# A change to a kernel

A Trainium2 kernel in Tile for eight cores. Each change is traced through the code before it is run; then its result is given, and at the end why.

## The reference

~~~python
import numpy as np
import jax
import jax.numpy as jnp
def _softmax(x, axis=-1):
    return jax.nn.softmax(x, axis=axis)
def _gelu(x):
    return jax.nn.gelu(x, approximate=True)
def _silu(x):
    return jax.nn.silu(x)
def _sigmoid(x):
    return jax.nn.sigmoid(x)
def _layernorm(x, axis=-1, eps=1e-05):
    m = jnp.mean(x, axis=axis, keepdims=True)
    v = jnp.var(x, axis=axis, keepdims=True)
    return (x - m) / jnp.sqrt(v + eps)
def _scatter_add(tgt, idx, src, axis=0):
    return tgt.at[idx].add(src)
def _segment_sum(src, seg, n):
    return jax.ops.segment_sum(src, seg, n)
kernel_name = 'mk_conv_preact_d1_conv_nhwc384_r2_fe2ccc'
def setup_float32(seed: int=0):
    np.random.seed(seed)
    _w = jnp.asarray
    def _rec_inputs():
        import jax
        import jax.numpy as jnp
        _gk = jax.random.key(0)
        x = -0.0001204 + 0.9999 * jax.random.normal(jax.random.fold_in(_gk, 1), (8, 56, 88, 192), jnp.float32)
        return x
    x = _rec_inputs()
    def _L0_conv_setup():
        import jax, jax.numpy as jnp
        import numpy as np
        WH, WW = (7, 11)
        NUM_HEADS = 8
        key = jax.random.key(0)
        ks = jax.random.split(key, 5)
        B, H, W, C = (8, 56, 88, 192)
        x = jax.random.normal(ks[0], (B, H, W, C), dtype=jnp.float32)
        s = 1.0 / np.sqrt(C)
        qkv_w = jax.random.normal(ks[1], (C, 3 * C), dtype=jnp.float32) * s
        qkv_b = jax.random.normal(ks[2], (3 * C,), dtype=jnp.float32) * 0.02
        proj_w = jax.random.normal(ks[3], (C, C), dtype=jnp.float32) * s
        proj_b = jax.random.normal(ks[4], (C,), dtype=jnp.float32) * 0.02
        return {'x': x, 'qkv_w': qkv_w, 'qkv_b': qkv_b, 'proj_w': proj_w, 'proj_b': proj_b}
    _L0_conv_all = _L0_conv_setup()
    _L0_conv_in = {k: v for k, v in _L0_conv_all.items() if k in ('qkv_w', 'qkv_b', 'proj_w', 'proj_b')}
    del _L0_conv_all
    return {'x': x, 'L0_conv_qkv_w': _L0_conv_in['qkv_w'], 'L0_conv_qkv_b': _L0_conv_in['qkv_b'], 'L0_conv_proj_w': _L0_conv_in['proj_w'], 'L0_conv_proj_b': _L0_conv_in['proj_b']}
def reference_float32(x, L0_conv_qkv_w, L0_conv_qkv_b, L0_conv_proj_w, L0_conv_proj_b):
    import jax
    import jax.numpy as jnp
    def _L0_conv_ref(x, qkv_w, qkv_b, proj_w, proj_b):
        import jax, jax.numpy as jnp
        import numpy as np
        WH, WW = (7, 11)
        NUM_HEADS = 8
        B, H, W, C = x.shape
        Wh, Ww = (WH, WW)
        nh = NUM_HEADS
        hd = C // nh
        pad_h = (Wh - H % Wh) % Wh
        pad_w = (Ww - W % Ww) % Ww
        xp = jnp.pad(x, ((0, 0), (0, pad_h), (0, pad_w), (0, 0)))
        Hp, Wp = (xp.shape[1], xp.shape[2])
        nH, nW = (Hp // Wh, Wp // Ww)
        xw = xp.reshape(B, nH, Wh, nW, Ww, C).transpose(0, 1, 3, 2, 4, 5)
        Bnw = B * nH * nW
        N = Wh * Ww
        xw = xw.reshape(Bnw, N, C)
        qkv = xw @ qkv_w + qkv_b
        q, k, v = jnp.split(qkv, 3, axis=-1)
        q = q.reshape(Bnw, N, nh, hd).transpose(0, 2, 1, 3)
        k = k.reshape(Bnw, N, nh, hd).transpose(0, 2, 1, 3)
        v = v.reshape(Bnw, N, nh, hd).transpose(0, 2, 1, 3)
        attn = jnp.einsum('bhnd,bhmd->bhnm', q, k) / jnp.sqrt(jnp.float32(hd)).astype(q.dtype)
        attn = jax.nn.softmax(attn, axis=-1)
        out = jnp.einsum('bhnm,bhmd->bhnd', attn, v)
        out = out.transpose(0, 2, 1, 3).reshape(Bnw, N, C)
        out = out @ proj_w + proj_b
        out = out.reshape(B, nH, nW, Wh, Ww, C).transpose(0, 1, 3, 2, 4, 5).reshape(B, Hp, Wp, C)
        if pad_h or pad_w:
            out = out[:, :H, :W, :]
        return out
    def _gn(v, G=32, eps=1e-05):
        B_, H_, W_, C_ = v.shape
        g = v.reshape(B_, H_, W_, G, C_ // G)
        m = jnp.mean(g, axis=(1, 2, 4), keepdims=True)
        s = jnp.var(g, axis=(1, 2, 4), keepdims=True)
        return ((g - m) / jnp.sqrt(s + eps)).reshape(v.shape)
    def _ln_c(v, eps=1e-06):
        m = jnp.mean(v, axis=-1, keepdims=True)
        s = jnp.var(v, axis=-1, keepdims=True)
        return (v - m) / jnp.sqrt(s + eps)
    def _ln_t(v, eps=1e-05):
        m = jnp.mean(v, axis=-1, keepdims=True)
        s = jnp.var(v, axis=-1, keepdims=True)
        return (v - m) / jnp.sqrt(s + eps)
    def _to_tokens(v):
        B_, H_, W_, C_ = v.shape
        return v.reshape(B_, H_ * W_, C_)
    def _from_tokens(t, like):
        return t.reshape(like.shape)
    x = x + _L0_conv_ref(_gn(x), L0_conv_qkv_w, L0_conv_qkv_b, L0_conv_proj_w, L0_conv_proj_b)
    return x
_drawn_inputs = setup_float32
def setup_float32(seed=0):
    import zlib
    import numpy as np
    out = dict(_drawn_inputs(seed))
    spreads = {}
    factors = {'L0_conv_qkv_b': 2.72, 'L0_conv_proj_b': 2.989}
    for name, (base, spread) in spreads.items():
        noise = np.random.default_rng([zlib.crc32(name.encode()), seed]).standard_normal(out[name].shape)
        drawn = base * np.exp(spread * noise) if base else spread * noise
        out[name] = jnp.asarray(drawn.astype(out[name].dtype))
    for name, factor in factors.items():
        out[name] = (out[name] * factor).astype(out[name].dtype)
    return out
def setup_inputs():
    return {k: jnp.asarray(v).astype(jnp.bfloat16) for k, v in setup_float32(0).items()}
def reference(**inputs):
    out = reference_float32(**{k: v.astype(jnp.float32) for k, v in inputs.items()})
    return jax.tree.map(lambda v: v.astype(jnp.bfloat16), out)
~~~

## The kernel

This version passes the check below.

~~~python
import contextlib
import math
import concourse.bass as bass
import concourse.tile as tile
from concourse import mybir
from concourse.libnrt import (
    PhysicalAddress,
    get_dma_mask_from_physical,
    logical_to_physical_core_id,
)
F32 = mybir.dt.float32
BF = mybir.dt.bfloat16
I16 = mybir.dt.int16
ALU = mybir.AluOpType
ACTF = mybir.ActivationFunctionType
ENG = mybir.EngineType
H, W, C = 56, 88, 192
T = H * W
NU = 20
UP = [128] * 16 + [108, 128, 128, 52]
OFF = [2 * sum(UP[:u]) for u in range(NU)]
NH, HD = 8, 24
WT = 77
SCALE = 1.0 / math.sqrt(HD)
EPS = 1e-5
RANGE = 60
GROUPS = [(w0, min(3, 64 - w0)) for w0 in range(0, 64, 3)]
KC = 96
UNITS_DONE = [2, 4, 7, 9, 12, 14, 17, 20]
def input_shard_spec():
    return {}
LOADS = [(0, 2), (2, 6), (6, 10), (10, 14), (14, 16), (16, 17), (17, 19), (19, 20)]
def load_image(nc, xn, xi):
    for u0, u1 in LOADS:
        p = UP[u0]
        nc.sync.dma_start(
            out=xn[0:p, u0:u1, :],
            in_=xi[OFF[u0] : OFF[u0] + 2 * p * (u1 - u0), :].rearrange(
                "(u p j) c -> p u (j c)", p=p, j=2),
        )
def kernel(tc, ins, outs):
    nc = tc.nc
    x = ins["x"]
    xf = x[:, :, :, :].flatten().rearrange("(i t c) -> i t c", c=C, t=T)
    qkv_w, qkv_b = ins["L0_conv_qkv_w"], ins["L0_conv_qkv_b"]
    proj_w, proj_b = ins["L0_conv_proj_w"], ins["L0_conv_proj_b"]
    outf = outs[0][:, :, :, :].flatten().rearrange("(i t c) -> i t c", c=C, t=T)
    with tc.sbuf_pool(name="const", bufs=1) as cp:
        xn = cp.tile([128, NU, 2 * C], BF, name="xn")
        recv = cp.tile([128, 7, NU, 2 * C], BF, name="recv")
        xT = cp.tile([128, 2, T], BF, name="xT")
        outT = xT
        nc.scalar.preload_act_table_set("natural_log_exp_and_others")
        flags = cp.tile([128, 8, 2], I16, name="flags")
        mm = cp.tile([128, 2], I16, name="mm")
        rmax = cp.tile([128, 2, 3 * WT], I16, name="rmax")
        rmin = cp.tile([128, 2, 3 * WT], I16, name="rmin")
        shift = cp.tile([128, 1], F32, name="shift")
        nc.gpsimd.memset(shift[:], -64 * math.log(2.0))
        nc.gpsimd.memset(flags[:], 127 << 7)
        nc.gpsimd.memset(rmax[:], 127 << 7)
        nc.gpsimd.memset(rmin[:], 127 << 7)
        for arm in tc.SwitchCoreId([ENG.SP], n=128):
            load_image(nc, xn, xf[arm.logical % 8])
        wt = cp.tile([KC, 2, 3 * C], BF, name="wt")
        nc.sync.dma_start(out=wt[:], in_=qkv_w[:, :].rearrange("(k p) n -> p k n", p=KC))
        ones = cp.tile([128, 128], BF, name="ones")
        ident = cp.tile([128, 128], BF, name="ident")
        mg = cp.tile([128, 2, 16, 6], F32, name="mg")
        nc.vector.memset(ones[:], 1.0)
        nc.vector.memset(mg[:], 1.0 / (6 * T))
        nc.gpsimd.affine_select(
            out=ident[:], in_=ones[:], pattern=[[1, 128]], compare_op=ALU.is_equal,
            fill=0.0, base=0, channel_multiplier=-1,
        )
        for k in range(2):
            nc.gpsimd.affine_select(
                out=mg[:, k], in_=mg[:, k], pattern=[[-6, 16], [0, 6]], compare_op=ALU.is_ge,
                fill=0.0, base=-32 * k, channel_multiplier=1,
            )
            nc.gpsimd.affine_select(
                out=mg[:, k], in_=mg[:, k], pattern=[[6, 16], [0, 6]], compare_op=ALU.is_ge,
                fill=0.0, base=5 + 32 * k, channel_multiplier=-1,
            )
        xw = cp.tile([128, 2, 64 * WT], BF, name="xw")
        nc.scalar.copy(
            out=xw[KC:128, 1, :], in_=ones[KC:128, 0:1].to_broadcast([128 - KC, 64 * WT]))
        two_ones = 1 + 16256 / 2**23
        nc.vector.memset(xw[KC:128, 0, :].bitcast(F32), two_ones)
        wqk = cp.tile([128, 2, 16, 32], BF, name="wqk")
        wv = cp.tile([128, 2, C], BF, name="wv")
        nc.vector.memset(wqk[:], 0.0)
        nc.vector.memset(wv[:], 0.0)
        NV = 3
        vts = []
        for i in range(NV):
            v = cp.tile([WT, 3, NH, 32], BF, name=f"v{i}")
            nc.gpsimd.memset(v[:], 0.0)
            nc.gpsimd.memset(v[:, :, :, HD : HD + 1], 1.0)
            vts.append(v)
        st = cp.tile([128, 2, 2], F32, name="st")
        brow = cp.tile([128, 8, 32], BF, name="brow")
        brv = cp.tile([128, C], BF, name="brv")
        nc.vector.memset(brow[:], 0.0)
        wpp = cp.tile([128, 2, C], BF, name="wpp")
        nc.vector.memset(wpp[:], 0.0)
        qb = qkv_b[:].rearrange("(o n) -> o n", o=1)
        nc.gpsimd.dma_start(
            out=brow[KC : KC + 1, :, 0:HD], in_=qb[:, 0:C].rearrange("o (h d) -> o h d", d=HD)
        )
        nc.gpsimd.dma_start(out=brv[KC : KC + 1, :], in_=qb[:, 2 * C :])
        for h in range(NH):
            nc.sync.dma_start(
                out=wpp[32 * (h % 4) : 32 * (h % 4) + HD, h // 4, :],
                in_=proj_w[HD * h : HD * h + HD, :],
            )
        nc.sync.dma_start(
            out=wpp[HD : HD + 1, 0, :], in_=proj_b[:].rearrange("(o n) -> o n", o=1)
        )
        junk = cp.tile([128, 2, KC], F32, name="junk")
        musq = cp.tile([KC, 2], F32, name="musq")
        var = cp.tile([KC, 2], F32, name="var")
        lnv = cp.tile([KC, 2], F32, name="lnv")
        rstd = cp.tile([KC, 2], F32, name="rstd")
        muh = cp.tile([KC, 2, 2], BF, name="muh")
        def moments(bank, extra_bank):
            g = [bank()[:, 0:KC], bank()[:, 0:KC]]
            sm = [bank()[:, 0:1], extra_bank()[:, 0:1]]
            two = xT[:, 0, 0 : 16 * C].rearrange("p (u c) -> p u c", c=C)
            four = xT[:, 1, 0 : 8 * C].rearrange("p (i c) -> p i c", c=C)
            def sums(rows, **fl):
                for k in range(2):
                    nc.tensor.matmul(
                        sm[k], lhsT=rows[:, 64 * k : 64 * k + 128], rhs=ones[0 : rows.shape[0], 0:1],
                        **fl)
            pending = []
            for u0, u1 in LOADS:
                p = UP[u0]
                for u in range(u0, u1):
                    for j in range(2):
                        for k in range(2):
                            xs = xn[0:p, u, j * C + 64 * k : j * C + 64 * k + 128]
                            nc.tensor.matmul(
                                g[k], lhsT=xs, rhs=xs[:, 32 * k : 32 * k + KC],
                                start=u == 0 and j == 0, stop=u == NU - 1 and j == 1)
                for i in pending:
                    sums(four[:, i], start=i == 0, stop=False)
                pending = []
                if p == 128 and u1 <= 16:
                    nc.vector.tensor_tensor(
                        out=two[:, u0:u1], in0=xn[:, u0:u1, 0:C], in1=xn[:, u0:u1, C:], op=ALU.add)
                    nc.vector.tensor_tensor(
                        out=four[:, u0 // 2 : u1 // 2], in0=two[:, u0:u1:2],
                        in1=two[:, u0 + 1 : u1 : 2], op=ALU.add)
                    pending = range(u0 // 2, u1 // 2)
                else:
                    for u in range(u0, u1):
                        for j in range(2):
                            sums(xn[0:p, u, j * C : j * C + C], start=False,
                                 stop=u == NU - 1 and j == 1)
            return g, sm
        def normalize_weights(bank, g, sm, between=lambda step: None):
            between("moments")
            pe = bank()[0:KC, 0:4].rearrange("p (k t) -> p k t", t=2)
            for k in range(2):
                nc.scalar.copy(out=st[:, k, 0:1], in_=sm[k])
            for k in range(2):
                nc.vector.scalar_tensor_tensor(
                    out=junk[:, k], in0=g[k], scalar=1.0,
                    in1=ident[:, 32 * k : 32 * k + KC], op0=ALU.mult, op1=ALU.mult,
                    accum_out=st[:, k, 1:2])
                nc.tensor.matmul(
                    pe[:, k, :], lhsT=mg[:, k].rearrange("p g c -> p (g c)"), rhs=st[:, k, :],
                    start=True, stop=True)
            between("sums")
            mu = pe[:, :, 0]
            nc.scalar.activation(out=musq[:], in_=mu, func=ACTF.Square)
            between("groups")
            nc.vector.tensor_tensor(out=var[:], in0=pe[:, :, 1], in1=musq[:], op=ALU.subtract)
            nc.vector.tensor_scalar(
                out=var[:], in0=var[:], scalar1=0.0, scalar2=EPS, op0=ALU.max, op1=ALU.add)
            nc.scalar.activation(out=lnv[:], in_=var[:], func=ACTF.Ln)
            nc.scalar.activation(out=rstd[:], in_=lnv[:], func=ACTF.Exp, scale=-0.5)
            nc.vector.tensor_scalar(
                out=muh[:, :, 0], in0=mu, scalar1=-1.0, scalar2=None, op0=ALU.mult)
            nc.vector.scalar_tensor_tensor(
                out=muh[:, :, 1], in0=mu, scalar=-1.0, in1=muh[:, :, 0],
                op0=ALU.mult, op1=ALU.subtract)
            between("std")
            def hd(ap):
                return ap.rearrange("p (h d) -> p h d", d=HD)
            nc.vector.tensor_scalar(
                out=wqk[0:KC, 0, :, 0:HD], in0=hd(wt[:, 0, 0 : 2 * C]),
                scalar1=rstd[:, 0:1], scalar2=None, op0=ALU.mult)
            nc.vector.tensor_scalar(
                out=wqk[0:KC, 1, :, 0:HD], in0=hd(wt[:, 1, 0 : 2 * C]),
                scalar1=rstd[:, 1:2], scalar2=None, op0=ALU.mult)
            for k in range(2):
                nc.vector.tensor_scalar(
                    out=wv[0:KC, k, :], in0=wt[:, k, 2 * C :],
                    scalar1=rstd[:, k : k + 1], scalar2=None, op0=ALU.mult)
            between("weights")
            for wsc, nb, bsrc, k0 in ((wqk, 256, brow[:].rearrange("o h d -> o (h d)"), 0),
                                      (wv, C, brv[:], 1)):
                row = bank()
                w2d = [
                    (wsc[:, k].rearrange("p h d -> p (h d)") if k0 == 0 else wsc[:, k])[:, 0:nb]
                    for k in range(2)
                ]
                orow = row[KC : KC + 1, 0:nb]
                for k in range(2):
                    for hl in range(2):
                        nc.tensor.matmul(
                            orow, lhsT=muh[:, k, hl : hl + 1], rhs=w2d[k][0:KC],
                            start=k == 0 and hl == 0, stop=k == 1 and hl == 1)
                nc.vector.tensor_tensor(
                    out=w2d[1][KC : KC + 1], in0=orow, in1=bsrc[KC : KC + 1], op=ALU.add)
                if k0 == 0:
                    between("q bias")
        with (
            tc.psum_pool(name="psN", bufs=1) as psN,
            tc.psum_pool(name="psM", bufs=3) as psM,
            tc.sbuf_pool(name="work", bufs=2) as wk,
            contextlib.ExitStack() as sps,
        ):
            def bank():
                return psM.tile([128, 512], F32, name="item")
            warm = bank()
            for _ in range(26):
                nc.tensor.matmul(warm[:, 0:128], lhsT=ones[:], rhs=ones[:], start=True, stop=True)
            xTv = xT[:].rearrange("c k (b r w q) -> c k b w r q", b=8, r=7, w=8)
            xwv = xw[:].rearrange("c k (b w r q) -> c k b w r q", b=8, r=7, w=8)
            pts = {}
            copied = [0, 0]
            def trans(pair, h0, h1, tile_):
                pt = tile_[0:KC, 0 : 512 * (h1 - h0)].rearrange(
                    "c (h j t) -> c h j t", h=h1 - h0, j=2)
                pts[pair, h0] = pt
                for half in range(h0, h1):
                    o = 0
                    for u in (2 * pair, 2 * pair + 1):
                        n = UP[u]
                        for j in range(2):
                            xs = xn[0:n, u, j * C + KC * half : j * C + KC * half + KC]
                            nc.tensor.transpose(
                                pt[:, half - h0, j, o : o + n], xs, ident[0:n, 0:n])
                        o += n
            def evac(pair, h0, h1, *cpys):
                end = OFF[2 * pair + 1] + 2 * UP[2 * pair + 1]
                n = (end - OFF[2 * pair]) // 2
                pt = pts.pop((pair, h0))
                for half in range(h0, h1):
                    cpys[half - h0](
                        out=xT[0:KC, half, OFF[2 * pair] : end].rearrange("c (t j) -> c j t", j=2),
                        in_=pt[:, half - h0, :, 0:n])
                    window_order(half, end)
            def window_order(half, end):
                while copied[half] < 8 and 616 * (copied[half] + 1) <= end:
                    b = copied[half]
                    for w0, w1 in ((0, 3), (3, 8)) if b == 0 else ((0, 8),):
                        nc.gpsimd.tensor_copy(
                            out=xwv[0:KC, half, b, w0:w1], in_=xTv[0:KC, half, b, w0:w1])
                    copied[half] += 1
            oTw = outT[:].rearrange("c k (b r w q) -> c k b w r q", b=8, r=7, w=8)
            groups = GROUPS
            NG = len(groups)
            events = []
            qks, Ps, dens, nums, lnds, pssd, todo = {}, {}, {}, {}, {}, {}, []
            def stage_qk(g, ts=(0, 1), cpy=nc.vector.tensor_copy):
                w0, nw = groups[g]
                n = nw * WT
                if g not in qks:
                    qks[g] = wk.tile([128, 2, 2, 3 * WT], BF, name="qk")
                qk = qks[g]
                tok = slice(w0 * WT, (w0 + nw) * WT)
                for t in ts:
                    pi = psM.tile([128, 2, 256], F32, name="item")
                    for a in range(2):
                        for k in range(2):
                            h0 = 8 * t + 4 * a
                            nc.tensor.matmul(
                                pi[:, a, 0:n],
                                lhsT=wqk[:, k, h0 : h0 + 4, :].rearrange("p h d -> p (h d)"),
                                rhs=xw[:, k, tok], start=k == 0, stop=k == 1)
                    cpy(out=qk[:, t, :, 0:n], in_=pi[:, :, 0:n])
            def stage_v(g, i0, ni, cpy=nc.scalar.copy):
                w0, nw = groups[g]
                ni = min(ni, nw - i0)
                if ni <= 0:
                    return None
                vt = vts[g % NV]
                pi = psM.tile([128, 2, 256], F32, name="item")
                for i in range(ni):
                    w = w0 + i0 + i
                    for k in range(2):
                        nc.tensor.matmul(
                            pi[0:WT, i, 0:C], lhsT=xw[:, k, w * WT : (w + 1) * WT],
                            rhs=wv[:, k, :], start=k == 0, stop=k == 1)
                dst = vt[:, i0 : i0 + ni, :, 0:HD]
                src = pi[0:WT, 0:ni, 0:C].rearrange("p i (h d) -> p i h d", d=HD)
                if i0 == 0:
                    nc.vector.tensor_copy(out=dst, in_=src)
                    return None
                return lambda: cpy(out=dst, in_=src)
            def stage_s(g):
                w0, nw = groups[g]
                qk = qks.pop(g)
                pss = pssd[g] = [psS.tile([128, 2, 512], F32, name="S") for _ in range(2)]
                for a in range(2):
                    for w in range(nw):
                        ws = slice(w * WT, w * WT + WT)
                        o = (a * nw + w) * WT
                        for j in range(4):
                            rs = slice(32 * j, 32 * j + HD)
                            nc.tensor.matmul(
                                pss[j // 2][0:WT, j % 2, o : o + WT],
                                lhsT=qk[rs, 1, a, ws], rhs=qk[rs, 0, a, ws],
                                start=True, stop=True)
            def stage_exp(g):
                n2 = 2 * groups[g][1] * WT
                P = Ps[g] = wk.tile([WT, 4, 6 * WT], BF, name="P")
                pss = pssd.pop(g)
                for jj in range(2):
                    nc.scalar.activation(
                        out=P[:, 2 * jj : 2 * jj + 2, 0:n2], in_=pss[jj][0:WT, :, 0:n2],
                        func=ACTF.Exp, scale=SCALE)
            def stage_den(g):
                n2 = 2 * groups[g][1] * WT
                if g < NG - 1:
                    dens[g] = psM.tile([128, 512], F32, name="item")
                else:
                    last = psS.tile([128, 2, 512], F32, name="S")
                    nums[g], dens[g] = last[:, 0], last[:, 1]
                for j in range(4):
                    nc.tensor.matmul(
                        dens[g][32 * j : 32 * j + 32, 0:n2], lhsT=ones[0:WT, 0:32],
                        rhs=Ps[g][:, j, 0:n2], start=True, stop=True)
            def stage_num(g):
                w0, nw = groups[g]
                P = Ps.pop(g)
                vt = vts[g % NV]
                if g not in nums:
                    nums[g] = psN.tile([128, 512], F32, name="num")
                for a in range(2):
                    for w in range(nw):
                        o = (a * nw + w) * WT
                        for j in range(4):
                            nc.tensor.matmul(
                                nums[g][32 * j : 32 * j + 32, o : o + WT],
                                lhsT=vt[:, w, 4 * a + j, :], rhs=P[:, j, o : o + WT],
                                start=True, stop=True)
            def stage_ln(g):
                n2 = 2 * groups[g][1] * WT
                lnds[g] = wk.tile([128, 2 * 3 * WT], F32, name="lnd")
                nc.scalar.activation(
                    out=lnds[g][:, 0:n2], in_=dens.pop(g)[:, 0:n2], func=ACTF.Ln,
                    scale=2.0**-64)
            def stage_rexp(g):
                w0, nw = groups[g]
                nc.scalar.activation(
                    out=xw[:, :, w0 * WT : (w0 + nw) * WT],
                    in_=lnds.pop(g)[:, 0 : 2 * nw * WT].rearrange("p (a n) -> p a n", a=2),
                    func=ACTF.Exp, scale=-1.0, bias=shift[:])
            def stage_mult(g):
                w0, nw = groups[g]
                num, rcp = nums.pop(g), xw[:, :, w0 * WT : (w0 + nw) * WT]
                n = nw * WT
                for b in range(w0 // 8, (w0 + nw - 1) // 8 + 1):
                    i0, i1 = max(w0, 8 * b) - w0, min(w0 + nw, 8 * b + 8) - w0
                    cols = slice(i0 * WT, i1 * WT)
                    for a in range(2):
                        nc.vector.tensor_tensor(
                            out=oTw[:, a, b, w0 + i0 - 8 * b : w0 + i1 - 8 * b],
                            in0=num[:, a * n : a * n + n][:, cols].rearrange(
                                "p (w r q) -> p w r q", r=7, q=11),
                            in1=rcp[:, a, cols].rearrange("p (w r q) -> p w r q", r=7, q=11),
                            op=ALU.mult)
                    if w0 + i1 == 8 * b + 8:
                        todo.extend(range(0 if b == 0 else UNITS_DONE[b - 1], UNITS_DONE[b]))
            def stage_proj(when):
                u = todo.pop(0)
                events.append((when, "unit", u))
                m = UP[u]
                pi = psM.tile([128, 2, 256], F32, name="item")
                for j in range(2):
                    for a in range(2):
                        nc.tensor.matmul(
                            pi[0:m, j, 0:C],
                            lhsT=outT[:, a, OFF[u] + j : OFF[u] + j + 2 * m - 1 : 2],
                            rhs=wpp[:, a, :], start=a == 0, stop=a == 1)
                xv = xn[0:m, u, :].rearrange("p (j c) -> p j c", j=2)
                nc.vector.tensor_tensor(out=xv, in0=pi[0:m, :, 0:C], in1=xv, op=ALU.add)
            dve, act = nc.vector.tensor_copy, nc.scalar.copy
            with tc.manual_schedule(engines={ENG.PE, ENG.Activation, ENG.DVE}):
                with tc.psum_pool(name="psT", bufs=4) as psT:
                    def tr(pair, half):
                        trans(pair, half, half + 1, psT.tile([128, 512], BF, name="pt"))
                    def ev(pair, half, cpy):
                        evac(pair, half, half + 1, cpy)
                    def between(step):
                        if step == "moments":
                            tr(0, 0)
                            tr(0, 1)
                        elif step == "sums":
                            ev(0, 0, act)
                            ev(0, 1, dve)
                        elif step == "groups":
                            tr(1, 0)
                            ev(1, 0, act)
                            tr(1, 1)
                            tr(2, 0)
                            tr(2, 1)
                        elif step == "std":
                            ev(1, 1, act)
                            tr(3, 0)
                            tr(3, 1)
                            ev(2, 0, act)
                            ev(2, 1, act)
                            ev(3, 0, act)
                        elif step == "weights":
                            ev(3, 1, dve)
                        elif step == "q bias":
                            stage_qk(0, (1,), act)
                            stage_qk(0, (0,), dve)
                    g, sm = moments(bank, lambda: psN.tile([128, 512], F32, name="num"))
                    normalize_weights(bank, g, sm, between)
                psS = sps.enter_context(tc.psum_pool(name="psS", bufs=2))
                stage_s(0)
                stage_v(0, 0, 2)
                stage_v(0, 2, 1, dve)()
                left = list(range(4, NU // 2))
                def keep_warm(n):
                    junk_bank = bank()
                    for _ in range(n):
                        nc.tensor.matmul(
                            junk_bank[:], lhsT=ones[:], rhs=xn[:, 0:2, 0:256], start=True, stop=True)
                SWITCH = 5
                for g in range(SWITCH):
                    stage_exp(g)
                    if g >= 2:
                        stage_mult(g - 2)
                    stage_qk(g + 1)
                    pairs = [left.pop(0) for _ in range(2 if g == 0 else 1)]
                    for pair, cpy in zip(pairs, (act if g == 0 else dve, dve)):
                        trans(pair, 0, 2, psM.tile([128, 1024], BF, name="item"))
                        evac(pair, 0, 2, cpy, cpy)
                    if g >= 1:
                        stage_den(g - 1)
                        stage_num(g - 1)
                        stage_ln(g - 1)
                        stage_rexp(g - 1)
                    stage_v(g + 1, 0, 2)
                    late = stage_v(g + 1, 2, 1)
                    if g == SWITCH - 1:
                        stage_den(g)
                    stage_s(g + 1)
                    late()
                AHEAD = NG - 3
                for g in range(SWITCH, NG + 1):
                    stage_ln(g - 1)
                    if g == AHEAD:
                        stage_rexp(g - 1)
                    if g < NG:
                        stage_exp(g)
                    ready = min(len(todo), 1)
                    if g != AHEAD + 1:
                        stage_mult(g - 2)
                    if g == AHEAD + 1:
                        stage_qk(g + 1)
                    for _ in range(ready):
                        stage_proj(g + 0.4)
                    if g + 1 < NG and g != AHEAD + 1:
                        stage_qk(g + 1)
                    if g == AHEAD:
                        stage_num(g - 1)
                        stage_mult(g - 1)
                    else:
                        stage_rexp(g - 1)
                    if todo and not ready and 15 <= g < NG:
                        stage_proj(g + 0.5)
                    late = None
                    if g + 1 < NG:
                        stage_v(g + 1, 0, 2)
                        late = stage_v(g + 1, 2, 1)
                    if todo and g >= AHEAD:
                        stage_proj(g + 0.6)
                    if g == NG - 1:
                        keep_warm(2)
                    if g < NG and g != AHEAD:
                        stage_num(g - 1)
                    if g < NG:
                        stage_den(g)
                    if g == NG - 1:
                        stage_num(g)
                    if g + 1 < NG:
                        stage_s(g + 1)
                    if late:
                        late()
                keep_warm(4)
                stage_mult(NG - 1)
                while todo:
                    stage_proj(NG + 0.9)
        def check_range(g):
            w0, nw = GROUPS[g]
            r = xw[:, :, w0 * WT : (w0 + nw) * WT].bitcast(I16)
            for acc, op in ((rmax, ALU.max), (rmin, ALU.min)):
                av = acc[:, :, 0 : nw * WT]
                nc.gpsimd.tensor_tensor(out=av, in0=av, in1=r, op=op)
        SHARED = 9
        halved = {UNITS_DONE[5]: NU, UNITS_DONE[6]: NU + 1}
        def pieces(u):
            if u < SHARED:
                return [(0, UP[u], u // 3)]
            sem = u - SHARED + SHARED // 3
            if u in halved:
                return [(0, 64, sem), (64, UP[u], halved[u] - SHARED + SHARED // 3)]
            return [(0, UP[u], sem)]
        LAST_SEM = NU + 2 - SHARED + SHARED // 3
        def reduce_range():
            for k, (acc, op) in enumerate(((rmax, ALU.max), (rmin, ALU.min))):
                nc.vector.tensor_reduce(
                    out=mm[:, k : k + 1], in_=acc[:], axis=mybir.AxisListType.XY, op=op)
        events += [(g + 1.85, "range", g) for g in range(len(GROUPS))]
        events.sort()
        with tc.collective(
            replica_groups=[list(range(8))], shared_outs=[recv[:], flags[:]], sems=LAST_SEM + 1
        ) as cc:
            for arm in tc.SwitchCoreId([ENG.Pool, ENG.SP, ENG.DVE], n=128):
                rank = arm.logical % 8
                phys = [logical_to_physical_core_id(arm.logical - rank + r) for r in range(8)]
                mask = [get_dma_mask_from_physical(p, phys[0]) for p in phys]
                pa = PhysicalAddress.from_phys(phys[0], node_id=arm.node_id_4)
                to0 = dict(pid=pa.pnc, routing_id=pa.rid, dma_engine_mask=mask[rank])
                arrivals = sum(bin(m).count("1") for m in mask[1:])
                if rank == 0:
                    cc.wait_entry_barrier(synchronizes=[recv[:], flags[:]])
                with tc.manual_schedule(engines={ENG.SP, ENG.Pool}):
                    for _, kind, i in events:
                        if kind == "range":
                            check_range(i)
                        elif rank:
                            for p0, p1, sem in pieces(i):
                                cc.remote_dma(
                                    recv[p0:p1, rank - 1, i, :], xn[p0:p1, i, :],
                                    remote_sem=cc.sems[sem], **to0)
                    reduce_range()
                    if rank:
                        cc.remote_dma(flags[:, rank - 1, :], mm[:], remote_sem=cc.sems[LAST_SEM], **to0)
                        continue
                    nc.gpsimd.tensor_copy(out=flags[:, 7, :], in_=mm[:])
                    cc.wait_inc(cc.sems[LAST_SEM], arrivals, acquire=[flags[:]])
                    def store(u, own):
                        m = UP[u]
                        ov = outf[:, OFF[u] : OFF[u] + 2 * m, :].rearrange(
                            "i (p j) c -> p i (j c)", j=2)
                        if own:
                            nc.sync.dma_start(out=ov[:, 0], in_=xn[0:m, u, :])
                            return
                        for p0, p1, sem in pieces(u):
                            if u >= SHARED:
                                cc.wait_inc(cc.sems[sem], arrivals, acquire=[recv[p0:p1, :, u, :]])
                            elif u % 3 == 0:
                                cc.wait_inc(
                                    cc.sems[sem], 3 * arrivals, acquire=[recv[:, :, u : u + 3, :]])
                            nc.sync.dma_start(out=ov[p0:p1, 1:8], in_=recv[p0:p1, :, u, :])
                    late = UNITS_DONE[5]
                    last = UNITS_DONE[6]
                    for u in range(late):
                        store(u, True)
                        store(u, False)
                    store(late, True)
                    store(late + 1, True)
                    store(late, False)
                    for u in range(late + 2, last):
                        store(u, True)
                    for u in range(late + 1, last):
                        store(u, False)
                    for u in range(last, NU):
                        store(u, True)
                    for u in range(last, NU):
                        store(u, False)
        ok = cp.tile([128, 8, 2], BF, name="ok")
        cnt = cp.tile([1, 1], mybir.dt.int32, name="cnt")
        with tc.psum_pool(name="psF", bufs=1) as psF:
            nc.vector.tensor_scalar(
                out=ok[:, :, 0], in0=flags[:, :, 0], scalar1=float((127 + RANGE) << 7), scalar2=None,
                op0=ALU.is_le)
            nc.vector.tensor_scalar(
                out=ok[:, :, 1], in0=flags[:, :, 1], scalar1=float((127 - RANGE) << 7), scalar2=None,
                op0=ALU.is_ge)
            pf = psF.tile([1, 16], F32, name="pf")
            nc.tensor.matmul(
                pf[:], lhsT=ones[:, 0:1], rhs=ok[:].rearrange("p r k -> p (r k)"),
                start=True, stop=True)
            tot = cp.tile([1, 1], F32, name="tot")
            nc.vector.tensor_reduce(
                out=tot[:], in_=pf[:], axis=mybir.AxisListType.X, op=ALU.add)
            nc.vector.tensor_copy(out=cnt[:], in_=tot[:])
        n_ok = nc.values_load(cnt[0:1, 0:1], min_val=0, max_val=128 * 16)
        with tc.If(n_ok < 128 * 16):
            with (
                tc.psum_pool(name="slowS", bufs=1) as slS,
                tc.psum_pool(name="slowM", bufs=4) as slM,
                tc.sbuf_pool(name="slow", bufs=1) as sl,
            ):
                slow_path(
                    tc, sl, slS, slM, ins, outs[0],
                    dict(xn=xn, wqk=wqk, wv=wv, ident=ident, ones=ones, xf=xf), normalize_weights)
def slow_path(tc, sl, slS, slM, ins, out, t, normalize_weights):
    nc = tc.nc
    x, proj_w, proj_b = ins["x"], ins["L0_conv_proj_w"], ins["L0_conv_proj_b"]
    wqk, wv, ident, ones, xn = t["wqk"], t["wv"], t["ident"], t["ones"], t["xn"]
    ds = bass.ds
    wpn = sl.tile([128, 2, C], BF, name="wpn")
    xwin = sl.tile([WT, C], BF, name="xwin")
    xt = sl.tile([128, 2, WT], BF, name="xt")
    qk = sl.tile([128, 2, 2, WT], BF, name="sqk")
    v = sl.tile([WT, NH, HD], BF, name="sv")
    mx = sl.tile([WT, 4], F32, name="mx")
    sf = sl.tile([WT, 4, WT], F32, name="sf")
    p = sl.tile([WT, 4, WT], BF, name="sp")
    den = sl.tile([WT, 4], F32, name="sden")
    rc = sl.tile([WT, 4], F32, name="src")
    pT = sl.tile([WT, 4, WT], BF, name="spT")
    o = sl.tile([WT, NH, HD], BF, name="so")
    oT = sl.tile([128, 2, WT], BF, name="soT")
    y = sl.tile([WT, C], BF, name="sy")
    mom = sl.tile([128, 2, KC + 1], F32, name="mom")
    nc.vector.memset(xn[:, 16:NU, :], 0.0)
    nc.vector.memset(wpn[:], 0.0)
    nc.vector.memset(xt[:], 1.0)
    nc.vector.memset(oT[:], 1.0)
    nc.sync.dma_start(out=wpn[0:KC], in_=proj_w[:, :].rearrange("(k p) n -> p k n", p=KC))
    nc.sync.dma_start(
        out=wpn[KC : KC + 1, 1, :], in_=proj_b[:].rearrange("(o n) -> o n", o=1))
    def bank(dt=F32):
        return slM.tile([128, 2048 // mybir.dt.size(dt)], dt, name="m")
    def window(im, b, w):
        for r in range(7):
            nc.sync.dma_start(
                out=xwin[11 * r : 11 * r + 11, :],
                in_=x[ds(im, 1), ds(b + r, 1), ds(w, 11), :].rearrange("i r q c -> (i r q) c"))
        pt = bank(BF)[0:KC, 0 : 2 * 128].rearrange("p (k n) -> p k n", k=2)
        for k in range(2):
            nc.tensor.transpose(
                pt[:, k, 0:WT], xwin[:, KC * k : KC * k + KC], ident[0:WT, 0:WT])
        nc.vector.tensor_copy(out=xt[0:KC], in_=pt[:, :, 0:WT])
        for i in range(2):
            pq = bank()[:, 0:256].rearrange("p (a n) -> p a n", a=2)
            for a in range(2):
                for k in range(2):
                    h0 = 8 * i + 4 * a
                    nc.tensor.matmul(
                        pq[:, a, 0:WT],
                        lhsT=wqk[:, k, h0 : h0 + 4, :].rearrange("p h d -> p (h d)"),
                        rhs=xt[:, k, :], start=k == 0, stop=k == 1)
            nc.vector.tensor_copy(out=qk[:, i], in_=pq[:, :, 0:WT])
        pv = bank()[0:WT, 0:C]
        for k in range(2):
            nc.tensor.matmul(pv, lhsT=xt[:, k, :], rhs=wv[:, k, :], start=k == 0, stop=k == 1)
        nc.vector.tensor_copy(out=v[:], in_=pv.rearrange("p (h d) -> p h d", d=HD))
        for a in range(2):
            s = slS.tile([WT, 4, 512], F32, name="ss")
            for j in range(4):
                rs = slice(32 * j, 32 * j + 32)
                nc.tensor.matmul(
                    s[:, j, 0:WT], lhsT=qk[rs, 0, a, :], rhs=qk[rs, 1, a, :],
                    start=True, stop=True)
            nc.vector.tensor_reduce(
                out=mx[:], in_=s[:, :, 0:WT], axis=mybir.AxisListType.X, op=ALU.max)
            for j in range(4):
                nc.vector.tensor_scalar(
                    out=sf[:, j, :], in0=s[:, j, 0:WT], scalar1=mx[:, j : j + 1], scalar2=None,
                    op0=ALU.subtract)
            nc.scalar.activation(out=p[:], in_=sf[:], func=ACTF.Exp, scale=SCALE)
            nc.vector.tensor_reduce(
                out=den[:], in_=p[:], axis=mybir.AxisListType.X, op=ALU.add)
            nc.vector.reciprocal(out=rc[:], in_=den[:])
            pp = bank(BF)[0:WT, 0:512].rearrange("p (j n) -> p j n", j=4)
            for j in range(4):
                nc.tensor.transpose(pp[:, j, 0:WT], p[:, j, :], ident[0:WT, 0:WT])
            nc.vector.tensor_copy(out=pT[:], in_=pp[:, :, 0:WT])
            po = bank()[0:WT, 0:128].rearrange("p (j d) -> p j d", j=4)
            for j in range(4):
                nc.tensor.matmul(
                    po[:, j, 0:HD], lhsT=pT[:, j, :], rhs=v[:, 4 * a + j, :],
                    start=True, stop=True)
            for j in range(4):
                nc.vector.tensor_scalar(
                    out=o[:, 4 * a + j, :], in0=po[:, j, 0:HD], scalar1=rc[:, j : j + 1],
                    scalar2=None, op0=ALU.mult)
        pt = bank(BF)[0:KC, 0 : 2 * 128].rearrange("p (k n) -> p k n", k=2)
        of = o[:].rearrange("p h d -> p (h d)")
        for k in range(2):
            nc.tensor.transpose(
                pt[:, k, 0:WT], of[:, KC * k : KC * k + KC], ident[0:WT, 0:WT])
        nc.vector.tensor_copy(out=oT[0:KC], in_=pt[:, :, 0:WT])
        py = bank()[0:WT, 0:C]
        for k in range(2):
            nc.tensor.matmul(py, lhsT=oT[:, k, :], rhs=wpn[:, k, :], start=k == 0, stop=k == 1)
        nc.vector.tensor_tensor(out=y[:], in0=py, in1=xwin[:], op=ALU.add)
        for r in range(7):
            nc.sync.dma_start(
                out=out[ds(im, 1), ds(b + r, 1), ds(w, 11), :].rearrange("i r q c -> (i r q) c"),
                in_=y[11 * r : 11 * r + 11, :])
    with tc.For_i(0, 8, 1) as im:
        load_image(nc, xn, t["xf"][ds(im, 1)].rearrange("i t c -> (i t) c"))
        nc.vector.memset(mom[:], 0.0)
        with tc.For_i(0, NU, 1) as u:
            xu = xn[:, ds(u, 1), :].rearrange("p u c -> p (u c)")
            pm = bank()[:, 0 : 2 * (KC + 1)].rearrange("p (k n) -> p k n", k=2)
            for k in range(2):
                for j in range(2):
                    xs = xu[:, j * C + 64 * k : j * C + 64 * k + 128]
                    nc.tensor.matmul(
                        pm[:, k, 0:KC], lhsT=xs, rhs=xs[:, 32 * k : 32 * k + KC],
                        start=j == 0, stop=j == 1)
                for j in range(2):
                    nc.tensor.matmul(
                        pm[:, k, KC:], lhsT=xu[:, j * C + 64 * k : j * C + 64 * k + 128],
                        rhs=ones[:, 0:1], start=j == 0, stop=j == 1)
            nc.vector.tensor_tensor(out=mom[:], in0=pm, in1=mom[:], op=ALU.add)
        normalize_weights(
            bank, [mom[:, k, 0:KC] for k in range(2)], [mom[:, k, KC:] for k in range(2)])
        with tc.For_i(0, H, 7) as b:
            with tc.For_i(0, W, 11) as w:
                window(im, b, w)
~~~

## The check

Each version is built for the chip and then run in the instruction-level simulator with its race detector on. The run must end, and the outputs must be finite and agree with the reference within bounds. A version can fail by a data race, a semaphore race, a deadlock, NaN or inf, wrong values, a read of memory that it has not written, or a refusal by the build. The simulator fills memory that was never written with NaN and refuses most reads of bytes that still belong to an earlier tile. Tile gives a tile its slot at its first write; tiles of one tag take their slots in the order in which the code first writes them, while other ready work may be reordered; a deadlock over slots is found when the kernel is built. The race detector takes semaphore waits and drains, with what follows from them, as order. Queue order serves between TensorE's matmuls and transposes, except in the row-tile case below; on another engine it does not order a compute instruction's write after an earlier compute instruction's read, whatever the distance. It also counts as data races, when nothing orders them, two engines on one PSUM bank and 32-partition quadrant, reads included; two matmuls from different row tiles of one tiling mode into one bank and quadrant; and two Pool instructions in which different Q7 cores both read or both write the same 16 partitions, the cores being counted from each operand's start partition. A wait on an engine's compute instruction covers its earlier compute instructions. Most reads of SBUF or PSUM bytes last written under another tensor's name are refused, padding included.

## Change 1, to the kernel above

~~~diff
--- before.py
+++ after.py
@@ -23,7 +23,8 @@
 WT = 77
 SCALE = 1.0 / math.sqrt(HD)
 EPS = 1e-5
-RANGE = 60
+SHIFT = 64
+RANGE = 40
 GROUPS = [(w0, min(3, 64 - w0)) for w0 in range(0, 64, 3)]
 KC = 96
 UNITS_DONE = [2, 4, 7, 9, 12, 14, 17, 20]
@@ -55,11 +56,11 @@
         mm = cp.tile([128, 2], I16, name="mm")
         rmax = cp.tile([128, 2, 3 * WT], I16, name="rmax")
         rmin = cp.tile([128, 2, 3 * WT], I16, name="rmin")
-        shift = cp.tile([128, 1], F32, name="shift")
-        nc.gpsimd.memset(shift[:], -64 * math.log(2.0))
-        nc.gpsimd.memset(flags[:], 127 << 7)
-        nc.gpsimd.memset(rmax[:], 127 << 7)
-        nc.gpsimd.memset(rmin[:], 127 << 7)
+        small = cp.tile([128, 32], BF, name="small")
+        nc.gpsimd.memset(small[:], 2.0**-SHIFT)
+        nc.gpsimd.memset(flags[:], (127 + SHIFT) << 7)
+        nc.gpsimd.memset(rmax[:], (127 + SHIFT) << 7)
+        nc.gpsimd.memset(rmin[:], (127 + SHIFT) << 7)
         for arm in tc.SwitchCoreId([ENG.SP], n=128):
             load_image(nc, xn, xf[arm.logical % 8])
         wt = cp.tile([KC, 2, 3 * C], BF, name="wt")
@@ -198,7 +199,7 @@
             for k in range(2):
                 nc.vector.tensor_scalar(
                     out=wv[0:KC, k, :], in0=wt[:, k, 2 * C :],
-                    scalar1=rstd[:, k : k + 1], scalar2=None, op0=ALU.mult)
+                    scalar1=rstd[:, k : k + 1], scalar2=2.0**-SHIFT, op0=ALU.mult, op1=ALU.mult)
             between("weights")
             for wsc, nb, bsrc, k0 in ((wqk, 256, brow[:].rearrange("o h d -> o (h d)"), 0),
                                       (wv, C, brv[:], 1)):
@@ -213,8 +214,9 @@
                         nc.tensor.matmul(
                             orow, lhsT=muh[:, k, hl : hl + 1], rhs=w2d[k][0:KC],
                             start=k == 0 and hl == 0, stop=k == 1 and hl == 1)
-                nc.vector.tensor_tensor(
-                    out=w2d[1][KC : KC + 1], in0=orow, in1=bsrc[KC : KC + 1], op=ALU.add)
+                nc.vector.scalar_tensor_tensor(
+                    out=w2d[1][KC : KC + 1], in0=bsrc[KC : KC + 1],
+                    scalar=1.0 if k0 == 0 else 2.0**-SHIFT, in1=orow, op0=ALU.mult, op1=ALU.add)
                 if k0 == 0:
                     between("q bias")
         with (
@@ -333,7 +335,7 @@
                     nums[g], dens[g] = last[:, 0], last[:, 1]
                 for j in range(4):
                     nc.tensor.matmul(
-                        dens[g][32 * j : 32 * j + 32, 0:n2], lhsT=ones[0:WT, 0:32],
+                        dens[g][32 * j : 32 * j + 32, 0:n2], lhsT=small[0:WT, :],
                         rhs=Ps[g][:, j, 0:n2], start=True, stop=True)
             def stage_num(g):
                 w0, nw = groups[g]
@@ -353,14 +355,13 @@
                 n2 = 2 * groups[g][1] * WT
                 lnds[g] = wk.tile([128, 2 * 3 * WT], F32, name="lnd")
                 nc.scalar.activation(
-                    out=lnds[g][:, 0:n2], in_=dens.pop(g)[:, 0:n2], func=ACTF.Ln,
-                    scale=2.0**-64)
+                    out=lnds[g][:, 0:n2], in_=dens.pop(g)[:, 0:n2], func=ACTF.Ln)
             def stage_rexp(g):
                 w0, nw = groups[g]
                 nc.scalar.activation(
                     out=xw[:, :, w0 * WT : (w0 + nw) * WT],
                     in_=lnds.pop(g)[:, 0 : 2 * nw * WT].rearrange("p (a n) -> p a n", a=2),
-                    func=ACTF.Exp, scale=-1.0, bias=shift[:])
+                    func=ACTF.Exp, scale=-1.0)
             def stage_mult(g):
                 w0, nw = groups[g]
                 num, rcp = nums.pop(g), xw[:, :, w0 * WT : (w0 + nw) * WT]
@@ -583,10 +584,10 @@
         cnt = cp.tile([1, 1], mybir.dt.int32, name="cnt")
         with tc.psum_pool(name="psF", bufs=1) as psF:
             nc.vector.tensor_scalar(
-                out=ok[:, :, 0], in0=flags[:, :, 0], scalar1=float((127 + RANGE) << 7), scalar2=None,
+                out=ok[:, :, 0], in0=flags[:, :, 0], scalar1=float((127 + SHIFT + RANGE) << 7), scalar2=None,
                 op0=ALU.is_le)
             nc.vector.tensor_scalar(
-                out=ok[:, :, 1], in0=flags[:, :, 1], scalar1=float((127 - RANGE) << 7), scalar2=None,
+                out=ok[:, :, 1], in0=flags[:, :, 1], scalar1=float((127 + SHIFT - RANGE) << 7), scalar2=None,
                 op0=ALU.is_ge)
             pf = psF.tile([1, 16], F32, name="pf")
             nc.tensor.matmul(
@@ -658,7 +659,9 @@
         pv = bank()[0:WT, 0:C]
         for k in range(2):
             nc.tensor.matmul(pv, lhsT=xt[:, k, :], rhs=wv[:, k, :], start=k == 0, stop=k == 1)
-        nc.vector.tensor_copy(out=v[:], in_=pv.rearrange("p (h d) -> p h d", d=HD))
+        nc.vector.tensor_scalar(
+            out=v[:], in0=pv.rearrange("p (h d) -> p h d", d=HD), scalar1=2.0**SHIFT, scalar2=None,
+            op0=ALU.mult)
         for a in range(2):
             s = slS.tile([WT, 4, 512], F32, name="ss")
             for j in range(4):
~~~

### Trace

1. Hunks in order.
 - Constants: `SHIFT = 64`, `RANGE` 60 to 40.
 - Setup: `shift` (F32, [128,1]) goes. `small` (BF, [128,32]) comes, filled with 2^-64. `flags`, `rmax` and `rmin` start at 191<<7.
 - `wv` scaling: a second immediate multiply by 2^-64.
 - Bias row: `tensor_tensor` becomes `scalar_tensor_tensor`, reading `brow`/`brv` and the PSUM row, writing partition 96 of `wqk`/`wv`.
 - `stage_den`: `lhsT` is `small[0:WT, :]`.
 - `stage_ln` and `stage_rexp`: scale and bias dropped.
 - `ok` thresholds move by SHIFT.
 - Slow path: `v` is multiplied by 2^64.
 - No semaphore, PSUM tag or loop changes.

2. `small`. `nc.gpsimd.memset(small[:], 2.0**-SHIFT)` writes all 128 partitions under that name before `stage_den` reads rows 0 to 76. The value 2^-64 is a power of two inside bf16's exponent range, hence exact. Shape: `small[0:WT, :]` is [77, 32], the shape of the old `ones[0:WT, 0:32]`, so each matmul still fills 32 partitions of one quadrant. Is the Pool write ordered before the PE read? Tile tracks the pair by tile access. Space: 64 bytes per partition against a small `shift` tile. The large tiles are `recv` 107,520, `xn` 15,360, `xT` and `xw` 19,712 each, and the rest with `work` is about 30 KB, around 193 KB against roughly 212,992 usable. Nothing tight.

3. Integer fills. (127+64)<<7 = 24,448 and the upper threshold (127+64+40)<<7 = 29,568, both below 32,767, so I16 holds them. Lower threshold: 151<<7 = 19,328. The initial 24,448 lies between them, so columns no group writes do not trip the test.

4. `wv` scaling. `scalar1=rstd[:, k : k + 1], scalar2=2.0**-SHIFT` pairs an fp32 [96,1] pointer with an fp32 immediate. One pointer scalar meets no dtype conflict. Values near 0.07·2^-64 are normal in bf16. Rows 0 to 95 of `wv` now hold w·rstd·2^-64. Exact scaling, no lost bits.

5. Bias row. For `wv`, `orow` = Σ muh·wv already carries 2^-64, and `brv`·2^-64 is added to it: consistent. For `wqk` the scalar is 1.0, with no change in value. Operands: in0 SBUF bf16 at partition 96, in1 PSUM fp32 at partition 96, out SBUF at partition 96. That is one PSUM tensor input, within the limit of one per VectorE instruction given in the Trainium skill's PSUM page, and one SBUF input, so the two-quadrant hang cannot apply. The write is to SBUF, so the 4-byte PSUM write rule is idle. Only partition 96 is written; the rows beyond stay at the memset zero.

6. Denominator chain. `dens[g]` = 2^-64·D, where D = ΣP. Before, `Ln` got `scale=2.0**-64`, so its input was the same 2^-64·D; the `lnd` value is unchanged. Then the old `Exp(-lnd + shift)` gave exp(64 ln2 - ln D - 64 ln2) = 1/D. The new `Exp(-lnd)` gives 2^64/D. So every rcp written into `xw` is 2^64 larger. For D near 77 to a few thousand, 2^64/D has a biased exponent near 180 to 185. `check_range` passes it between 151 and 231, so `n_ok` is 2048 and the fast path's result stands.

7. Numerator chain: does everything multiplied by that rcp carry 2^-64? `stage_num` uses `lhsT=vt[:, w, 4 * a + j, :]`, 32 columns per head. Columns 0:HD come from `stage_v`, `dst = vt[:, i0 : i0 + ni, :, 0:HD]`, which is xw·wv and so carries 2^-64. With rcp those give ΣPv/D, correct. Columns 25 to 31 are zero from `nc.gpsimd.memset(v[:], 0.0)`: 0·2^64 = 0.

8. Column 24 is set by `nc.gpsimd.memset(v[:, :, :, HD : HD + 1], 1.0)`. That line is not in the diff, and no later write reaches column HD, since `dst` stops at HD. Hence `nums[g]` at partition 32j+24 is Σ P·1 = D, without 2^-64. `stage_mult` forms D·(2^64/D) = 2^64 there, where the old code formed 1.

9. Who consumes that row? `wpp[HD : HD + 1, 0, :]` is loaded with `proj_b`, the constant row that adds the output bias. In `stage_proj`, `lhsT=outT[:, a, ...]`, `rhs=wpp[:, a, :]`, a = 0 takes partition 24: 2^64·proj_b. Partitions 56, 88 and 120 at a = 0, and all four at a = 1, meet zero rows of `wpp` (memset, with head loads filling only 24 rows of each 32), so they add 0.
 First trip: group 0, window 0, partition 24 of `outT` holds about 1.8e19. Middle group 10 and last group 21 (one window, denominators taken from `last[:, 1]`) get the same, since both use `vts[g % NV]` and `small`.
 With proj_b about 0.06 (0.02·2.989), the PSUM sum is about 1e18. `stage_proj` adds xn and writes bf16: about 1e18, finite, far below bf16's maximum near 3e38. The other terms of order 1 vanish beside it. No inf arises: 2^64 in bf16 is exact or off by a rounding, and products stay near 1e18.

10. Could the slow path hide this? It runs under `tc.If(n_ok < 128 * 16)`. Step 6 gives exponents inside the window, and the flags carry no measure of the numerator, so it is skipped. Its own `v` multiply by 2^64 undoes the `wv` scaling: in0 is one PSUM input, out is SBUF, legal. It uses `wpn` with a constant-one row in `oT`, so it would itself be correct.

11. Ordering around the new instructions. Each replaces one of the same engine and operands, apart from `small` and the dropped `shift`; no wait is removed by hand. Pool's fills sit at setup on tiles distinct from one another. No new race is seen.

12. Weighing. Build and ordering look clean, range flags stay quiet, and all intermediates are finite. The one certain fault is that the ones column of the `vts` tiles stays at 1.0 while rcp grew by 2^64, so proj_b enters multiplied by 2^64 on every token of every image. The forecast is finite but grossly wrong outputs.

Verdict before the run: it gives wrong values (chance of passing: 3 in 100).

### Result

The version gave wrong values.

~~~text
AssertionError: relative error 1.082830e+18 > 2e-2
assert 1.0828298097627094e+18 < 0.02
~~~

## Trying a fix

Step 8 found this fault and step 9 followed it to `proj_b`. The message's relative error, 1.08e18, is about 2^64 · 0.06, the size step 9 gives. The memset of column `HD` in each `vts` tile must supply 2^-SHIFT; scaling `proj_b` instead would round it for nothing.

~~~diff
--- before.py
+++ after.py
@@ -98,5 +98,5 @@
             v = cp.tile([WT, 3, NH, 32], BF, name=f"v{i}")
             nc.gpsimd.memset(v[:], 0.0)
-            nc.gpsimd.memset(v[:, :, :, HD : HD + 1], 1.0)
+            nc.gpsimd.memset(v[:, :, :, HD : HD + 1], 2.0**-SHIFT)
             vts.append(v)
         st = cp.tile([128, 2, 2], F32, name="st")
~~~

Partition 24 of the numerator becomes 2^-64·D, so `stage_mult` forms 1 again and `proj_b` enters once. 2^-64 is exact in bf16, and the sums stay normal in fp32. Only an immediate changes, so space, order and engines stay as they were. The remaining risk is a second value fault that the 1e18 error hid, such as in `Exp` near 40 or in the range flags; both work out within bounds. Chance of passing: 94 in 100.

The patched version was refused by the build.

~~~text
(TensorTensor: I-3543)Source Kernel "test_kernel:timed_kernel"File "kernel.py",line 509 [ERROR] [NCC_EBIR039] Integer operation max with dtype int16 not supported on Pool engine - This operation/dtype combination is not supported on Pool engine. Bitwise ops (and, or, xor, not) are only supported on DVE for 32-bit integers. abs_value_int is a unary op and not valid for TensorTensor.
~~~

### A second try, on top of the first

The first fault is no longer what the message names, but a refusal by the build prints no values, so it does not show them cured. The refusal is of `kernel.py`, line 509: integer `max`, dtype int16, on Pool. Counted back from the diff's last hunk but one, line 509 is `nc.gpsimd.tensor_tensor(out=av, in0=av, in1=r, op=op)` in `check_range`; `av` is a slice of the I16 tiles `rmax` or `rmin`, and `r` is `xw` bitcast to I16. Neither change 1 nor the first patch touches that line. The `min` of the same loop likely meets the same rule. The repair has to supply both operations on an engine that takes them. VectorE fits: `reduce_range` already runs int16 `max` and `min` there, and `ENG.DVE` is among the arms' engines. Comparing as bf16 might lose a NaN that the integer view catches.

~~~diff
--- before.py
+++ after.py
@@ -507,5 +507,5 @@
             for acc, op in ((rmax, ALU.max), (rmin, ALU.min)):
                 av = acc[:, :, 0 : nw * WT]
-                nc.gpsimd.tensor_tensor(out=av, in0=av, in1=r, op=op)
+                nc.vector.tensor_tensor(out=av, in0=av, in1=r, op=op)
         SHARED = 9
         halved = {UNITS_DONE[5]: NU, UNITS_DONE[6]: NU + 1}
~~~

VectorE computes in fp32, which holds every int16 exactly, so `rmax` and `rmin` come out the same. Both inputs start at partition 0, so no quadrant differs, and Tile orders the reads of `xw` and the chain through each accumulator. No space or semaphore count changes. The risks are VectorE lying outside the arms' manual schedule, which `reduce_range` already does, and a further refusal by the build that this one hid. Chance of passing: 83 in 100.

The patched version passed the check.

The pass confirms the scaled column `HD`, and that the build takes both int16 operations on VectorE; it was not run on a chip. The first patch cures the wrong values; the second meets the refusal by moving `check_range` from Pool to VectorE. The first try's "would round it for nothing" is false: 2^-64 scales `proj_b` exactly in bf16. `min` on Pool was never tested alone.

## Why change 1 failed

Every row of the numerator that `stage_mult` multiplies by 2^64/D and that meets a nonzero row of `wpp` must carry 2^-64, unless that row of `wpp` carries it instead, the constant one at partition 24 included; this is arithmetic in the code, so a chip computing these lines would be harmed too (not run). Before the change the reciprocal was 1/D, so 1.0 was right there. The range flags read only the reciprocals in `xw`.

The refusal is a separate rule of the build: Pool takes no int16 `max` of two tensors. The starting kernel holds the same line and is stated to pass, and the version with change 1 alone was built and ran as far as a comparison of values, so nothing in change 1 brought the refusal about, and what set it off in that one build is not shown.

The trace in hindsight. Steps 8 and 9 decided the values.

The first result settles that the outputs stay finite. The pass of the patched version settles, in the simulator, that the other hunks outside the slow path are sound for these inputs. The slow path's new multiply was judged from code alone. That path rewrites every output without the v tiles, the flags do not read them, and moving `check_range` to VectorE leaves the extremes the same. So the failing and the patched version could not have given different outputs had they entered it.

To carry over. When a scale factor is moved from one side of a quotient into the operands of the other, list every column that shares the quotient, constant columns such as the ones that carry a bias among them, and check that each one carries the factor, unless it is zero, nothing nonzero is multiplied with it later, or what is multiplied with it later carries the factor instead.
